# A change to a kernel

A Trainium2 kernel in Tile for eight cores. Each change is traced through the code before it is run; then its result is given, and at the end why.

## The inputs

From the reference program:

~~~python
kernel_name = 'mk_flamingo_gated_d1_seqx_r4_a30753'
~~~

The reference program's inputs, by name, type and shape, before any split over the cores:

~~~text
x: bfloat16 [32, 256, 256]
ctx_1024: bfloat16 [32, 256, 256]
g_xattn: bfloat16 [1]
g_ffn: bfloat16 [1]
L0_xattn_Wq: bfloat16 [256, 1024]
L0_xattn_Wkv: bfloat16 [256, 2048]
L0_xattn_Wout: bfloat16 [1024, 256]
L0_xattn_bout: bfloat16 [256]
L0_ffn_ln1_g: bfloat16 [256]
L0_ffn_ln1_b: bfloat16 [256]
L0_ffn_w1: bfloat16 [1024, 256]
L0_ffn_b1: bfloat16 [1024]
L0_ffn_ln2_g: bfloat16 [1024]
L0_ffn_ln2_b: bfloat16 [1024]
L0_ffn_w2: bfloat16 [256, 1024]
L0_ffn_b2: bfloat16 [256]
~~~

## The kernel

This version passes the check below.

~~~python
import ml_dtypes
import numpy as np
from concourse import mybir
F32 = mybir.dt.float32
BF16 = mybir.dt.bfloat16
FP16 = mybir.dt.float16
AF = mybir.ActivationFunctionType
OP = mybir.AluOpType
AX = mybir.AxisListType
ET = mybir.EngineType
P = 128
D = 256
H = 1024
NT = 8
G = 2
NG = NT // G
MAGIC = 1536.0
LN_EPS = 1e-5
FLOOR = 1e-5
def input_shard_spec():
    cores = ("core_a", "core_b", "hbm")
    return {"x": (cores, None, None), "ctx_1024": (cores, None, None)}
def kernel(tc, ins, outs):
    nc = tc.nc
    out = outs[0]
    ident_bf = nc.inline_tensor(np.eye(P, dtype=ml_dtypes.bfloat16), name="ident_bf")
    ident_hf = nc.inline_tensor(np.eye(P, dtype=np.float16), name="ident_hf")
    x_v = ins["x"][:, :, :].rearrange("b s d -> (b s) d").rearrange("(p j) d -> p j d", p=P)
    c_v = ins["ctx_1024"][:, :, :].rearrange("b s d -> (b s) d").rearrange("(p j) d -> p j d", p=P)
    out_v = (
        out[:, :, :]
        .rearrange("b s d -> (b s) d")
        .rearrange("(r p j) d -> p r (j d)", r=8, p=P)
    )
    with (
        tc.sbuf_pool(name="const", bufs=1) as const,
        tc.sbuf_pool(name="work", bufs=3) as work,
        tc.sbuf_pool(name="xst", bufs=4) as xst,
        tc.sbuf_pool(name="small", bufs=6) as small,
        tc.psum_pool(name="psU", bufs=2) as psU,
        tc.psum_pool(name="psY", bufs=1) as psY,
        tc.psum_pool(name="psX", bufs=1) as psX,
        tc.psum_pool(name="psQ", bufs=1) as psQ,
        tc.psum_pool(name="psO", bufs=1) as psO,
    ):
        idb = const.tile([P, P], BF16, name="idb")
        idh = const.tile([P, P], FP16, name="idh")
        wv = const.tile([P, 2, H], BF16, name="wv")
        wo = const.tile([P, 8, D], BF16, name="wo")
        w1 = const.tile([P, 8 * D], BF16, name="w1")
        w2 = const.tile([P, 2 * H], BF16, name="w2")
        xs = [const.tile([P, G * D], BF16, name=f"xs{g}") for g in range(NG)]
        cs = [const.tile([P, G * D], BF16, name=f"cs{g}") for g in range(NG)]
        b1row = const.tile([1, H], BF16, name="b1row")
        borow = const.tile([1, D], BF16, name="borow")
        bog = const.tile([1, G * D], BF16, name="bog")
        ones1 = const.tile([1, P], BF16, name="ones1")
        onesf = const.tile([P, P], F32, name="onesf")
        b2b = const.tile([P, D], BF16, name="b2b")
        g1b = const.tile([P, G * D], BF16, name="g1b")
        l1b = const.tile([P, G * D], BF16, name="l1b")
        g2b = const.tile([P, H], BF16, name="g2b")
        l2b = const.tile([P, H], BF16, name="l2b")
        gates = const.tile([P, 2], BF16, name="gates")
        def bcast(k):
            return ins[k][:].partition_broadcast(P)
        def half(v, g):
            return v[:, g * G : (g + 1) * G, :].rearrange("p j d -> p (j d)")
        nc.scalar.preload_act_table(AF.Gelu)
        nc.sync.dma_start(idb[:], ident_bf[:])
        nc.scalar.dma_start(gates[:, 0:1], bcast("g_xattn"))
        nc.sync.dma_start(wv[:], ins["L0_xattn_Wkv"][:, H : 2 * H].rearrange("(k p) f -> p k f", p=P))
        nc.scalar.dma_start(wo[:], ins["L0_xattn_Wout"][:, :].rearrange("(k p) f -> p k f", p=P))
        nc.sync.dma_start(cs[0][:], half(c_v, 0))
        nc.sync.dma_start(xs[0][:], half(x_v, 0))
        nc.gpsimd.dma_start(borow[:], ins["L0_xattn_bout"][:].partition_broadcast(1))
        nc.gpsimd.dma_start(idh[:], ident_hf[:])
        nc.sync.dma_start(w1[:].rearrange("p (k f) -> p k f", k=8), ins["L0_ffn_w1"][:, :].rearrange("(k p) f -> p k f", p=P))
        for i in range(G):
            nc.gpsimd.dma_start(g1b[:, i * D : (i + 1) * D], bcast("L0_ffn_ln1_g"))
            nc.gpsimd.dma_start(l1b[:, i * D : (i + 1) * D], bcast("L0_ffn_ln1_b"))
        nc.gpsimd.dma_start(b1row[:], ins["L0_ffn_b1"][:].partition_broadcast(1))
        nc.sync.dma_start(cs[1][:], half(c_v, 1))
        nc.sync.dma_start(xs[1][:], half(x_v, 1))
        nc.gpsimd.dma_start(gates[:, 1:2], bcast("g_ffn"))
        nc.gpsimd.dma_start(b2b[:], bcast("L0_ffn_b2"))
        nc.gpsimd.dma_start(g2b[:], bcast("L0_ffn_ln2_g"))
        nc.gpsimd.dma_start(l2b[:], bcast("L0_ffn_ln2_b"))
        nc.sync.dma_start(w2[:].rearrange("p (k f) -> p k f", k=2), ins["L0_ffn_w2"][:, :].rearrange("(k p) f -> p k f", p=P))
        for g in range(2, NG):
            nc.sync.dma_start(cs[g][:], half(c_v, g))
            nc.sync.dma_start(xs[g][:], half(x_v, g))
        nc.vector.memset(ones1[:], 1.0)
        nc.vector.memset(onesf[:], 1.0)
        mhalf = const.tile([P, G], F32, name="mhalf")
        nc.vector.memset(mhalf[:], -0.5)
        tgx = const.tile([P, 1], F32, name="tgx")
        nc.scalar.activation(tgx[:], gates[:, 0:1], AF.Tanh)
        wvT = const.tile([P, 8, D], BF16, name="wvT")
        for h in range(2):
            pt = (psX if h == 0 else psQ).tile([P, 4, D], BF16, tag="T")
            for i in range(4):
                for c in range(2):
                    n = h * 4 + i
                    nc.tensor.transpose(pt[:, i, c * P : (c + 1) * P], wv[:, c, n * P : (n + 1) * P], idb[:])
            nc.vector.tensor_copy(wvT[:, h * 4 : h * 4 + 4, :], pt[:])
        M = const.tile([P, 2, D], BF16, name="M")
        for c in range(2):
            pm = psO.tile([P, D], F32, tag="O")
            for n in range(8):
                nc.tensor.matmul(pm[:], wvT[:, n, c * P : (c + 1) * P], wo[:, n, :], start=(n == 0), stop=(n == 7))
            nc.scalar.activation(M[:, c, :], pm[:], AF.Copy, scale=tgx[:])
        for i in range(G):
            nc.scalar.activation(bog[:, i * D : (i + 1) * D], borow[:], AF.Copy, scale=tgx[0:1, :])
        def absmean(w, name):
            scr = work.tile([P, 2048], BF16, tag="wscr")
            tot = const.tile([P, 1], F32, name=name + "tot")
            nc.scalar.activation(scr[:], w[:], AF.Abs, accum_out=tot[:])
            ps = psO.tile([P, 1], F32, tag="O")
            nc.tensor.matmul(ps[:], onesf[:], tot[:], start=True, stop=True)
            mean = const.tile([P, 1], F32, name=name + "mean")
            nc.vector.tensor_scalar(mean[:], ps[:], 1.0 / (D * H), FLOOR, OP.mult, OP.max)
            inv = const.tile([P, 1], F32, name=name + "inv")
            nc.vector.reciprocal(inv[:], mean[:])
            return mean, inv
        def ternary(eng, w, inv, name):
            q = const.tile([P, 2048], FP16, name=name + "q")
            eng.tensor_scalar(q[:], w[:], inv[:], MAGIC, OP.mult, OP.add)
            q2 = const.tile([P, 2048], FP16, name=name + "q2")
            eng.tensor_scalar(q2[:], q[:], MAGIC + 1.0, MAGIC - 1.0, OP.min, OP.max)
            return q2
        xT = {}
        xbs = {}
        us = {}
        def xstage(g):
            pct = psX.tile([P, G, 2, P], BF16, tag="T")
            for i in range(G):
                for c in range(2):
                    nc.tensor.transpose(pct[:, i, c, :], cs[g][:, i * D + c * P : i * D + (c + 1) * P], idb[:])
            ctT = xst.tile([P, G, 2, P], BF16, tag="ctT")
            nc.scalar.copy(ctT[:], pct[:])
            py = psY.tile([P, G * D], F32, tag="Y")
            for i in range(G):
                sl = slice(i * D, (i + 1) * D)
                nc.tensor.matmul(py[:, sl], idb[:], xs[g][:, sl], start=True, stop=False)
                nc.tensor.matmul(py[:, sl], ones1[:], bog[:, sl], start=False, stop=False)
                for c in range(2):
                    nc.tensor.matmul(py[:, sl], ctT[:, i, c, :], M[:, c, :], start=False, stop=(c == 1))
            st = small.tile([P, G, 6], F32, tag="st")
            mv = small.tile([P, G, 2], F32, tag="mv")
            for i in range(G):
                nc.vector.bn_stats(st[:, i, :], py[:, i * D : (i + 1) * D])
            for i in range(G):
                nc.vector.bn_aggr(mv[:, i, :], st[:, i, :])
            vv = small.tile([P, G], F32, tag="vv")
            nc.vector.tensor_scalar(vv[:], mv[:, :, 1], 1.0 + LN_EPS, LN_EPS * LN_EPS, OP.mult, OP.add)
            rr = small.tile([P, G], F32, tag="rr")
            nc.gpsimd.tensor_tensor(rr[:], vv[:], mhalf[:], OP.pow)
            xb = xst.tile([P, G * D], F32, tag="xb")
            nc.vector.tensor_tensor(xb[:], py[:], b2g[:], OP.add)
            nmr = small.tile([P, G], F32, tag="nmr")
            nc.vector.scalar_tensor_tensor(nmr[:], mv[:, :, 0], -1.0, rr[:], OP.mult, OP.mult)
            z = xst.tile([P, G * D], BF16, tag="z")
            for i in range(G):
                sl = slice(i * D, (i + 1) * D)
                nc.scalar.activation(z[:, sl], py[:, sl], AF.Identity, bias=nmr[:, i : i + 1], scale=rr[:, i : i + 1])
            z2 = xst.tile([P, G * D], BF16, tag="z2")
            h1 = xst.tile([P, G, D], BF16, tag="h1")
            nc.vector.tensor_tensor(z2[:], z[:], g1b[:], OP.mult)
            nc.vector.tensor_tensor(h1[:].rearrange("p a b -> p (a b)"), z2[:], l1b[:], OP.add)
            am = small.tile([P, G], F32, tag="am")
            nc.vector.tensor_reduce(am[:], h1[:], AX.X, OP.max, apply_absolute_value=True)
            amc = small.tile([P, G], F32, tag="amc")
            nc.vector.tensor_scalar(amc[:], am[:], FLOOR, 1.0 / 127.0, OP.max, OP.mult)
            s1 = small.tile([P, G], F32, tag="s1")
            nc.vector.reciprocal(s1[:], amc[:])
            stp = small.tile([P, G], F32, tag="stp")
            nc.vector.tensor_scalar(stp[:], amc[:], mw1[:], None, OP.mult)
            q1 = xst.tile([P, G, D], FP16, tag="q1")
            hd = xst.tile([P, G, D], BF16, tag="hd")
            for i in range(G):
                nc.gpsimd.tensor_scalar(q1[:, i, :], h1[:, i, :], s1[:, i : i + 1], MAGIC, OP.mult, OP.add)
                nc.gpsimd.tensor_scalar(hd[:, i, :], q1[:, i, :], -MAGIC, stp[:, i : i + 1], OP.add, OP.mult)
            pht = psX.tile([P, G, 2, P], BF16, tag="T")
            for i in range(G):
                for c in range(2):
                    nc.tensor.transpose(pht[:, i, c, :], hd[:, i, c * P : (c + 1) * P], idb[:])
            hT = xst.tile([P, G, 2, P], BF16, tag="hT")
            nc.scalar.copy(hT[:], pht[:])
            xT[g] = hT
            xbs[g] = xb
        def main_a(j):
            g, i = divmod(j, G)
            hT = xT[g]
            pu = psU.tile([P, H], F32, tag="U")
            for f in range(2):
                sl = slice(f * 512, (f + 1) * 512)
                nc.tensor.matmul(pu[:, sl], ones1[:], b1row[:, sl], start=True, stop=False)
                for c in range(2):
                    nc.tensor.matmul(pu[:, sl], hT[:, i, c, :], w1T[:, c, sl], start=False, stop=(c == 1))
            u = work.tile([P, H], BF16, tag="u")
            su = small.tile([P, 2], F32, tag="su")
            nc.scalar.activation(u[:], pu[:], AF.Gelu, accum_out=su[:, 0:1])
            scr = work.tile([P, H], BF16, tag="scr")
            nc.scalar.activation(scr[:], u[:], AF.Square, scale=1.0 / 32.0, accum_out=su[:, 1:2])
            nm2 = small.tile([P, 1], F32, tag="nm2")
            nc.vector.scalar_tensor_tensor(nm2[:], su[:, 0:1], -1.0 / (H * H), su[:, 0:1], OP.mult, OP.mult)
            var = small.tile([P, 1], F32, tag="var")
            nc.vector.tensor_scalar(var[:], nm2[:], su[:, 1:2], 0.0, OP.add, OP.max)
            vae = small.tile([P, 1], F32, tag="vae")
            nc.vector.tensor_scalar(vae[:], var[:], LN_EPS, None, OP.add)
            r2 = small.tile([P, 1], F32, tag="r2")
            nc.gpsimd.tensor_tensor(r2[:], vae[:], mhalf[:, 0:1], OP.pow)
            me = small.tile([P, 1], F32, tag="me")
            nc.vector.tensor_scalar(me[:], su[:, 0:1], 1.0 / H, None, OP.mult)
            t = work.tile([P, H], BF16, tag="t")
            nc.vector.tensor_scalar(t[:], u[:], me[:], r2[:], OP.subtract, OP.mult)
            a = work.tile([P, H], BF16, tag="a")
            nc.gpsimd.tensor_tensor(a[:], t[:], g2b[:], OP.mult)
            c2 = work.tile([P, H], BF16, tag="c2")
            nc.vector.tensor_tensor(c2[:], a[:], l2b[:], OP.add)
            am2 = small.tile([P, 1], F32, tag="am2")
            nc.vector.tensor_reduce(am2[:], c2[:], AX.X, OP.max, apply_absolute_value=True)
            ac2 = small.tile([P, 1], F32, tag="ac2")
            nc.vector.tensor_scalar(ac2[:], am2[:], FLOOR, 1.0 / 127.0, OP.max, OP.mult)
            s2 = small.tile([P, 1], F32, tag="s2")
            nc.vector.reciprocal(s2[:], ac2[:])
            dq = small.tile([P, 1], F32, tag="dq")
            nc.gpsimd.tensor_scalar(dq[:], ac2[:], sc2[:], 1.0, OP.mult, OP.mult)
            q2 = work.tile([P, H], FP16, tag="q2")
            nc.vector.tensor_scalar(q2[:], c2[:], s2[:], MAGIC, OP.mult, OP.add)
            us[j] = (q2, dq)
        def main_b(j):
            g, i = divmod(j, G)
            q2, dq = us.pop(j)
            pq = psQ.tile([P, H], FP16, tag="T")
            for n in range(8):
                nc.tensor.transpose(pq[:, n * P : (n + 1) * P], q2[:, n * P : (n + 1) * P], idh[:])
            qT = work.tile([P, H], BF16, tag="qT")
            nc.scalar.activation(qT[:], pq[:], AF.Copy, bias=-MAGIC)
            po = psO.tile([P, D], F32, tag="O")
            for n in range(8):
                nc.tensor.matmul(po[:], qT[:, n * P : (n + 1) * P], w2T[:, n, :], start=(n == 0), stop=(n == 7))
            nc.vector.scalar_tensor_tensor(mine[j][:], po[:], dq[:], xbs[g][:, i * D : (i + 1) * D], OP.mult, OP.add)
        mine = [const.tile([P, D], BF16, name=f"mine{j}") for j in range(NT)]
        every = [const.tile([P, 8, D], BF16, name=f"every{j}") for j in range(NT)]
        with tc.collective(
            replica_groups=[list(range(8))], shared_outs=[e[:] for e in every], sems=NT
        ) as cc:
            mw1, inv1 = absmean(w1, "w1")
            w1q = ternary(nc.vector, w1, inv1, "w1")
            w1T = const.tile([P, 2, H], BF16, name="w1T")
            for c in range(2):
                pt = psQ.tile([P, H], FP16, tag="T")
                for n in range(8):
                    nc.tensor.transpose(pt[:, n * P : (n + 1) * P], w1q[:, n * D + c * P : n * D + (c + 1) * P], idh[:])
                nc.vector.tensor_scalar(w1T[:, c, :], pt[:], -MAGIC, None, OP.add)
            tgf = const.tile([P, 1], F32, name="tgf")
            nc.scalar.activation(tgf[:], gates[:, 1:2], AF.Tanh)
            b2g = const.tile([P, G * D], F32, name="b2g")
            for i in range(G):
                nc.gpsimd.tensor_scalar(b2g[:, i * D : (i + 1) * D], b2b[:], tgf[:], 1.0, OP.mult, OP.mult)
            xstage(0)
            xstage(1)
            mw2, inv2 = absmean(w2, "w2")
            w2q = ternary(nc.gpsimd, w2, inv2, "w2")
            w2T = const.tile([P, 8, D], BF16, name="w2T")
            for h in range(2):
                pt = psQ.tile([P, 4, D], FP16, tag="T")
                for i in range(4):
                    for c in range(2):
                        n = h * 4 + i
                        nc.tensor.transpose(pt[:, i, c * P : (c + 1) * P], w2q[:, c * H + n * P : c * H + (n + 1) * P], idh[:])
                nc.scalar.activation(w2T[:, h * 4 : h * 4 + 4, :], pt[:], AF.Copy, bias=-MAGIC)
            sc2 = const.tile([P, 1], F32, name="sc2")
            nc.vector.tensor_scalar(sc2[:], mw2[:], tgf[:], None, OP.mult)
            main_a(0)
            main_a(1)
            xstage(2)
            main_a(2)
            main_b(0)
            main_a(3)
            main_b(1)
            xstage(3)
            main_a(4)
            main_b(2)
            main_a(5)
            main_b(3)
            main_a(6)
            main_b(4)
            main_a(7)
            main_b(5)
            main_b(6)
            main_b(7)
            for j in range(NT):
                inc = cc.remote_dma_broadcast_einops(
                    every[j][:], mine[j][:], remote_sem=cc.sems[j], repeat="R p f -> S p R f"
                )
            for j in range(NT):
                cc.wait_inc(cc.sems[j], inc, acquire=[every[j][:]])
                nc.sync.dma_start(out_v[:, :, j * D : (j + 1) * D], every[j][:])
~~~

## The check

Each version is built for the chip and then run in the instruction-level simulator with its race detector on. The run must end, and the outputs must be finite and agree with the reference within bounds. A version can fail by a data race, a semaphore race, a deadlock, NaN or inf, wrong values, a read of memory that it has not written, or a refusal by the build. The simulator fills memory that was never written with NaN and refuses most reads of bytes that still belong to an earlier tile. Tile gives a tile its slot at its first write; tiles of one tag take their slots in the order in which the code first writes them, while other ready work may be reordered; a deadlock over slots is found when the kernel is built.

## Change 1, to the kernel above

~~~diff
--- before.py
+++ after.py
@@ -73,20 +73,20 @@
         nc.scalar.dma_start(wo[:], ins["L0_xattn_Wout"][:, :].rearrange("(k p) f -> p k f", p=P))
         nc.sync.dma_start(cs[0][:], half(c_v, 0))
         nc.sync.dma_start(xs[0][:], half(x_v, 0))
+        nc.scalar.dma_start(w1[:].rearrange("p (k f) -> p k f", k=8), ins["L0_ffn_w1"][:, :].rearrange("(k p) f -> p k f", p=P))
         nc.gpsimd.dma_start(borow[:], ins["L0_xattn_bout"][:].partition_broadcast(1))
         nc.gpsimd.dma_start(idh[:], ident_hf[:])
-        nc.sync.dma_start(w1[:].rearrange("p (k f) -> p k f", k=8), ins["L0_ffn_w1"][:, :].rearrange("(k p) f -> p k f", p=P))
         for i in range(G):
             nc.gpsimd.dma_start(g1b[:, i * D : (i + 1) * D], bcast("L0_ffn_ln1_g"))
             nc.gpsimd.dma_start(l1b[:, i * D : (i + 1) * D], bcast("L0_ffn_ln1_b"))
+        nc.gpsimd.dma_start(gates[:, 1:2], bcast("g_ffn"))
+        nc.gpsimd.dma_start(b2b[:], bcast("L0_ffn_b2"))
         nc.gpsimd.dma_start(b1row[:], ins["L0_ffn_b1"][:].partition_broadcast(1))
         nc.sync.dma_start(cs[1][:], half(c_v, 1))
         nc.sync.dma_start(xs[1][:], half(x_v, 1))
-        nc.gpsimd.dma_start(gates[:, 1:2], bcast("g_ffn"))
-        nc.gpsimd.dma_start(b2b[:], bcast("L0_ffn_b2"))
+        nc.sync.dma_start(w2[:].rearrange("p (k f) -> p k f", k=2), ins["L0_ffn_w2"][:, :].rearrange("(k p) f -> p k f", p=P))
         nc.gpsimd.dma_start(g2b[:], bcast("L0_ffn_ln2_g"))
         nc.gpsimd.dma_start(l2b[:], bcast("L0_ffn_ln2_b"))
-        nc.sync.dma_start(w2[:].rearrange("p (k f) -> p k f", k=2), ins["L0_ffn_w2"][:, :].rearrange("(k p) f -> p k f", p=P))
         for g in range(2, NG):
             nc.sync.dma_start(cs[g][:], half(c_v, g))
             nc.sync.dma_start(xs[g][:], half(x_v, g))
@@ -94,45 +94,77 @@
         nc.vector.memset(onesf[:], 1.0)
         mhalf = const.tile([P, G], F32, name="mhalf")
         nc.vector.memset(mhalf[:], -0.5)
+        epst = const.tile([P, 1], F32, name="epst")
+        nc.vector.memset(epst[:], LN_EPS)
         tgx = const.tile([P, 1], F32, name="tgx")
-        nc.scalar.activation(tgx[:], gates[:, 0:1], AF.Tanh)
+        tgf = const.tile([P, 1], F32, name="tgf")
+        b2g = const.tile([P, G * D], F32, name="b2g")
         wvT = const.tile([P, 8, D], BF16, name="wvT")
-        for h in range(2):
-            pt = (psX if h == 0 else psQ).tile([P, 4, D], BF16, tag="T")
-            for i in range(4):
-                for c in range(2):
-                    n = h * 4 + i
-                    nc.tensor.transpose(pt[:, i, c * P : (c + 1) * P], wv[:, c, n * P : (n + 1) * P], idb[:])
-            nc.vector.tensor_copy(wvT[:, h * 4 : h * 4 + 4, :], pt[:])
         M = const.tile([P, 2, D], BF16, name="M")
-        for c in range(2):
-            pm = psO.tile([P, D], F32, tag="O")
-            for n in range(8):
-                nc.tensor.matmul(pm[:], wvT[:, n, c * P : (c + 1) * P], wo[:, n, :], start=(n == 0), stop=(n == 7))
-            nc.scalar.activation(M[:, c, :], pm[:], AF.Copy, scale=tgx[:])
-        for i in range(G):
-            nc.scalar.activation(bog[:, i * D : (i + 1) * D], borow[:], AF.Copy, scale=tgx[0:1, :])
-        def absmean(w, name):
-            scr = work.tile([P, 2048], BF16, tag="wscr")
-            tot = const.tile([P, 1], F32, name=name + "tot")
-            nc.scalar.activation(scr[:], w[:], AF.Abs, accum_out=tot[:])
+        w1T = const.tile([P, 2, H], BF16, name="w1T")
+        w2T = const.tile([P, 8, D], BF16, name="w2T")
+        sc2 = const.tile([P, 1], F32, name="sc2")
+        def fold_m():
+            nc.scalar.activation(tgx[:], gates[:, 0:1], AF.Tanh)
+            for h in range(2):
+                pt = (psX if h == 0 else psQ).tile([P, 4, D], BF16, tag="T")
+                for i in range(4):
+                    for c in range(2):
+                        n = h * 4 + i
+                        nc.tensor.transpose(pt[:, i, c * P : (c + 1) * P], wv[:, c, n * P : (n + 1) * P], idb[:])
+                nc.vector.tensor_copy(wvT[:, h * 4 : h * 4 + 4, :], pt[:])
+            for i in range(G):
+                nc.scalar.activation(bog[:, i * D : (i + 1) * D], borow[:], AF.Copy, scale=tgx[0:1, :])
+            for c in range(2):
+                pm = (psO if c == 0 else psY).tile([P, D], F32, tag="O" if c == 0 else "Y")
+                for n in range(8):
+                    nc.tensor.matmul(pm[:], wvT[:, n, c * P : (c + 1) * P], wo[:, n, :], start=(n == 0), stop=(n == 7))
+                nc.scalar.activation(M[:, c, :], pm[:], AF.Copy, scale=tgx[:])
+        def ternary(w, name, dst, dst_eng):
+            tot = const.tile([P, 2], F32, name=name + "tot")
+            scr = work.tile([P, H], BF16, tag="scr")
+            nc.scalar.activation(scr[:], w[:, 0:H], AF.Abs, accum_out=tot[:, 0:1])
+            nc.vector.tensor_reduce(tot[:, 1:2], w[:, H:], AX.X, OP.add, apply_absolute_value=True)
             ps = psO.tile([P, 1], F32, tag="O")
-            nc.tensor.matmul(ps[:], onesf[:], tot[:], start=True, stop=True)
+            nc.tensor.matmul(ps[:], onesf[:], tot[:, 0:1], start=True, stop=False)
+            nc.tensor.matmul(ps[:], onesf[:], tot[:, 1:2], start=False, stop=True)
             mean = const.tile([P, 1], F32, name=name + "mean")
             nc.vector.tensor_scalar(mean[:], ps[:], 1.0 / (D * H), FLOOR, OP.mult, OP.max)
             inv = const.tile([P, 1], F32, name=name + "inv")
             nc.vector.reciprocal(inv[:], mean[:])
-            return mean, inv
-        def ternary(eng, w, inv, name):
             q = const.tile([P, 2048], FP16, name=name + "q")
-            eng.tensor_scalar(q[:], w[:], inv[:], MAGIC, OP.mult, OP.add)
             q2 = const.tile([P, 2048], FP16, name=name + "q2")
-            eng.tensor_scalar(q2[:], q[:], MAGIC + 1.0, MAGIC - 1.0, OP.min, OP.max)
-            return q2
-        xT = {}
-        xbs = {}
-        us = {}
-        def xstage(g):
+            for f in range(2):
+                sl = slice(f * H, (f + 1) * H)
+                nc.vector.tensor_scalar(q[:, sl], w[:, sl], inv[:], MAGIC, OP.mult, OP.add)
+                nc.vector.tensor_scalar(q2[:, sl], q[:, sl], MAGIC + 1.0, MAGIC - 1.0, OP.min, OP.max)
+            return q2, mean
+        def w1_prep():
+            w1q, mean = ternary(w1, "w1", None, None)
+            pts = [(psQ if c == 0 else psX).tile([P, H], FP16, tag="T", name=f"w1p{c}") for c in range(2)]
+            for n in range(8):
+                for c in range(2):
+                    nc.tensor.transpose(pts[c][:, n * P : (n + 1) * P], w1q[:, n * D + c * P : n * D + (c + 1) * P], idh[:])
+            nc.vector.tensor_scalar(w1T[:, 0, :], pts[0][:], -MAGIC, None, OP.add)
+            nc.scalar.activation(w1T[:, 1, :], pts[1][:], AF.Copy, bias=-MAGIC)
+            return mean
+        def w2_prep_a():
+            w2q, mean = ternary(w2, "w2", None, None)
+            nc.vector.tensor_scalar(sc2[:], mean[:], tgf[:], None, OP.mult)
+            return w2q
+        def w2_prep_b(w2q):
+            for h in range(2):
+                pt = psQ.tile([P, 4, D], FP16, tag="T")
+                for i in range(4):
+                    for c in range(2):
+                        n = h * 4 + i
+                        nc.tensor.transpose(pt[:, i, c * P : (c + 1) * P], w2q[:, c * H + n * P : c * H + (n + 1) * P], idh[:])
+                if h == 0:
+                    nc.scalar.activation(w2T[:, 0:4, :], pt[:], AF.Copy, bias=-MAGIC)
+                else:
+                    nc.vector.tensor_scalar(w2T[:, 4:8, :], pt[:], -MAGIC, None, OP.add)
+        xS = {}
+        def x_pe(g):
             pct = psX.tile([P, G, 2, P], BF16, tag="T")
             for i in range(G):
                 for c in range(2):
@@ -146,6 +178,9 @@
                 nc.tensor.matmul(py[:, sl], ones1[:], bog[:, sl], start=False, stop=False)
                 for c in range(2):
                     nc.tensor.matmul(py[:, sl], ctT[:, i, c, :], M[:, c, :], start=False, stop=(c == 1))
+            xS[g] = py
+        def x_early(g):
+            py = xS[g]
             st = small.tile([P, G, 6], F32, tag="st")
             mv = small.tile([P, G, 2], F32, tag="mv")
             for i in range(G):
@@ -164,6 +199,9 @@
             for i in range(G):
                 sl = slice(i * D, (i + 1) * D)
                 nc.scalar.activation(z[:, sl], py[:, sl], AF.Identity, bias=nmr[:, i : i + 1], scale=rr[:, i : i + 1])
+            xS[g] = (z, xb)
+        def x_late(g, eng):
+            z, xb = xS[g]
             z2 = xst.tile([P, G * D], BF16, tag="z2")
             h1 = xst.tile([P, G, D], BF16, tag="h1")
             nc.vector.tensor_tensor(z2[:], z[:], g1b[:], OP.mult)
@@ -179,48 +217,67 @@
             q1 = xst.tile([P, G, D], FP16, tag="q1")
             hd = xst.tile([P, G, D], BF16, tag="hd")
             for i in range(G):
-                nc.gpsimd.tensor_scalar(q1[:, i, :], h1[:, i, :], s1[:, i : i + 1], MAGIC, OP.mult, OP.add)
-                nc.gpsimd.tensor_scalar(hd[:, i, :], q1[:, i, :], -MAGIC, stp[:, i : i + 1], OP.add, OP.mult)
+                eng.tensor_scalar(q1[:, i, :], h1[:, i, :], s1[:, i : i + 1], MAGIC, OP.mult, OP.add)
+                eng.tensor_scalar(hd[:, i, :], q1[:, i, :], -MAGIC, stp[:, i : i + 1], OP.add, OP.mult)
+            xS[g] = (hd, xb)
+        def x_tr(g):
+            hd, xb = xS[g]
             pht = psX.tile([P, G, 2, P], BF16, tag="T")
             for i in range(G):
                 for c in range(2):
                     nc.tensor.transpose(pht[:, i, c, :], hd[:, i, c * P : (c + 1) * P], idb[:])
             hT = xst.tile([P, G, 2, P], BF16, tag="hT")
             nc.scalar.copy(hT[:], pht[:])
-            xT[g] = hT
-            xbs[g] = xb
-        def main_a(j):
+            xS[g] = (hT, xb)
+        S = {}
+        def mm1(j):
+            if j >= NT:
+                return
             g, i = divmod(j, G)
-            hT = xT[g]
+            hT = xS[g][0]
             pu = psU.tile([P, H], F32, tag="U")
             for f in range(2):
                 sl = slice(f * 512, (f + 1) * 512)
                 nc.tensor.matmul(pu[:, sl], ones1[:], b1row[:, sl], start=True, stop=False)
                 for c in range(2):
                     nc.tensor.matmul(pu[:, sl], hT[:, i, c, :], w1T[:, c, sl], start=False, stop=(c == 1))
+            S[j] = pu
+        def gelu(j):
+            pu = S[j]
             u = work.tile([P, H], BF16, tag="u")
             su = small.tile([P, 2], F32, tag="su")
             nc.scalar.activation(u[:], pu[:], AF.Gelu, accum_out=su[:, 0:1])
             scr = work.tile([P, H], BF16, tag="scr")
             nc.scalar.activation(scr[:], u[:], AF.Square, scale=1.0 / 32.0, accum_out=su[:, 1:2])
-            nm2 = small.tile([P, 1], F32, tag="nm2")
-            nc.vector.scalar_tensor_tensor(nm2[:], su[:, 0:1], -1.0 / (H * H), su[:, 0:1], OP.mult, OP.mult)
-            var = small.tile([P, 1], F32, tag="var")
-            nc.vector.tensor_scalar(var[:], nm2[:], su[:, 1:2], 0.0, OP.add, OP.max)
+            S[j] = (u, su)
+        def stats(j):
+            u, su = S[j]
+            me = small.tile([P, 1], F32, tag="me")
+            nc.vector.tensor_scalar(me[:], su[:, 0:1], 1.0 / H, None, OP.mult)
+            nm = small.tile([P, 1], F32, tag="nm")
+            nc.vector.scalar_tensor_tensor(nm[:], me[:], me[:], epst[:], OP.mult, OP.subtract)
             vae = small.tile([P, 1], F32, tag="vae")
-            nc.vector.tensor_scalar(vae[:], var[:], LN_EPS, None, OP.add)
+            nc.vector.tensor_scalar(vae[:], su[:, 1:2], nm[:], LN_EPS, OP.subtract, OP.max)
             r2 = small.tile([P, 1], F32, tag="r2")
             nc.gpsimd.tensor_tensor(r2[:], vae[:], mhalf[:, 0:1], OP.pow)
-            me = small.tile([P, 1], F32, tag="me")
-            nc.vector.tensor_scalar(me[:], su[:, 0:1], 1.0 / H, None, OP.mult)
+            S[j] = (u, me, r2)
+        def norm(j):
+            u, me, r2 = S[j]
             t = work.tile([P, H], BF16, tag="t")
             nc.vector.tensor_scalar(t[:], u[:], me[:], r2[:], OP.subtract, OP.mult)
             a = work.tile([P, H], BF16, tag="a")
             nc.gpsimd.tensor_tensor(a[:], t[:], g2b[:], OP.mult)
+            S[j] = a
+        def addb(j):
             c2 = work.tile([P, H], BF16, tag="c2")
-            nc.vector.tensor_tensor(c2[:], a[:], l2b[:], OP.add)
+            nc.vector.tensor_tensor(c2[:], S[j][:], l2b[:], OP.add)
+            S[j] = c2
+        def amax(j):
             am2 = small.tile([P, 1], F32, tag="am2")
-            nc.vector.tensor_reduce(am2[:], c2[:], AX.X, OP.max, apply_absolute_value=True)
+            nc.vector.tensor_reduce(am2[:], S[j][:], AX.X, OP.max, apply_absolute_value=True)
+            S[j] = (S[j], am2)
+        def quant(j):
+            c2, am2 = S[j]
             ac2 = small.tile([P, 1], F32, tag="ac2")
             nc.vector.tensor_scalar(ac2[:], am2[:], FLOOR, 1.0 / 127.0, OP.max, OP.mult)
             s2 = small.tile([P, 1], F32, tag="s2")
@@ -229,73 +286,89 @@
             nc.gpsimd.tensor_scalar(dq[:], ac2[:], sc2[:], 1.0, OP.mult, OP.mult)
             q2 = work.tile([P, H], FP16, tag="q2")
             nc.vector.tensor_scalar(q2[:], c2[:], s2[:], MAGIC, OP.mult, OP.add)
-            us[j] = (q2, dq)
-        def main_b(j):
-            g, i = divmod(j, G)
-            q2, dq = us.pop(j)
+            S[j] = (q2, dq)
+        def trq(j):
+            q2, dq = S[j]
             pq = psQ.tile([P, H], FP16, tag="T")
             for n in range(8):
                 nc.tensor.transpose(pq[:, n * P : (n + 1) * P], q2[:, n * P : (n + 1) * P], idh[:])
             qT = work.tile([P, H], BF16, tag="qT")
             nc.scalar.activation(qT[:], pq[:], AF.Copy, bias=-MAGIC)
+            S[j] = (qT, dq)
+        def mm2(j):
+            qT, dq = S[j]
             po = psO.tile([P, D], F32, tag="O")
             for n in range(8):
                 nc.tensor.matmul(po[:], qT[:, n * P : (n + 1) * P], w2T[:, n, :], start=(n == 0), stop=(n == 7))
-            nc.vector.scalar_tensor_tensor(mine[j][:], po[:], dq[:], xbs[g][:, i * D : (i + 1) * D], OP.mult, OP.add)
+            S[j] = (po, dq)
+        def fin(j):
+            g, i = divmod(j, G)
+            po, dq = S[j]
+            nc.vector.scalar_tensor_tensor(mine[j][:], po[:], dq[:], xS[g][1][:, i * D : (i + 1) * D], OP.mult, OP.add)
         mine = [const.tile([P, D], BF16, name=f"mine{j}") for j in range(NT)]
         every = [const.tile([P, 8, D], BF16, name=f"every{j}") for j in range(NT)]
-        with tc.collective(
-            replica_groups=[list(range(8))], shared_outs=[e[:] for e in every], sems=NT
-        ) as cc:
-            mw1, inv1 = absmean(w1, "w1")
-            w1q = ternary(nc.vector, w1, inv1, "w1")
-            w1T = const.tile([P, 2, H], BF16, name="w1T")
-            for c in range(2):
-                pt = psQ.tile([P, H], FP16, tag="T")
-                for n in range(8):
-                    nc.tensor.transpose(pt[:, n * P : (n + 1) * P], w1q[:, n * D + c * P : n * D + (c + 1) * P], idh[:])
-                nc.vector.tensor_scalar(w1T[:, c, :], pt[:], -MAGIC, None, OP.add)
-            tgf = const.tile([P, 1], F32, name="tgf")
-            nc.scalar.activation(tgf[:], gates[:, 1:2], AF.Tanh)
-            b2g = const.tile([P, G * D], F32, name="b2g")
-            for i in range(G):
-                nc.gpsimd.tensor_scalar(b2g[:, i * D : (i + 1) * D], b2b[:], tgf[:], 1.0, OP.mult, OP.mult)
-            xstage(0)
-            xstage(1)
-            mw2, inv2 = absmean(w2, "w2")
-            w2q = ternary(nc.gpsimd, w2, inv2, "w2")
-            w2T = const.tile([P, 8, D], BF16, name="w2T")
-            for h in range(2):
-                pt = psQ.tile([P, 4, D], FP16, tag="T")
-                for i in range(4):
-                    for c in range(2):
-                        n = h * 4 + i
-                        nc.tensor.transpose(pt[:, i, c * P : (c + 1) * P], w2q[:, c * H + n * P : c * H + (n + 1) * P], idh[:])
-                nc.scalar.activation(w2T[:, h * 4 : h * 4 + 4, :], pt[:], AF.Copy, bias=-MAGIC)
-            sc2 = const.tile([P, 1], F32, name="sc2")
-            nc.vector.tensor_scalar(sc2[:], mw2[:], tgf[:], None, OP.mult)
-            main_a(0)
-            main_a(1)
-            xstage(2)
-            main_a(2)
-            main_b(0)
-            main_a(3)
-            main_b(1)
-            xstage(3)
-            main_a(4)
-            main_b(2)
-            main_a(5)
-            main_b(3)
-            main_a(6)
-            main_b(4)
-            main_a(7)
-            main_b(5)
-            main_b(6)
-            main_b(7)
-            for j in range(NT):
-                inc = cc.remote_dma_broadcast_einops(
+        def ok(j):
+            return 0 <= j < NT
+        with (
+            tc.collective(replica_groups=[list(range(8))], shared_outs=[e[:] for e in every], sems=NT) as cc,
+            tc.manual_schedule(engines={ET.PE, ET.Activation, ET.DVE, ET.Pool}),
+        ):
+            incs = {}
+            def send(j):
+                incs[j] = cc.remote_dma_broadcast_einops(
                     every[j][:], mine[j][:], remote_sem=cc.sems[j], repeat="R p f -> S p R f"
                 )
+            fold_m()
+            x_pe(0)
+            mw1 = None
+            nc.scalar.activation(tgf[:], gates[:, 1:2], AF.Tanh)
+            for i in range(G):
+                nc.gpsimd.tensor_scalar(b2g[:, i * D : (i + 1) * D], b2b[:], tgf[:], 1.0, OP.mult, OP.mult)
+            x_early(0)
+            mw1 = w1_prep()
+            x_late(0, nc.vector)
+            x_tr(0)
+            x_pe(1)
+            mm1(0)
+            x_early(1)
+            for k in range(NT + 3):
+                j1, j2 = k - 1, k - 2
+                early = {1: 2, 3: 3}.get(k)
+                late = {0: 1, 2: 2, 4: 3}.get(k)
+                if ok(k):
+                    gelu(k)
+                if early:
+                    x_pe(early)
+                if ok(j2):
+                    trq(j2)
+                mm1(k + 1) if late is None else None
+                if early:
+                    x_early(early)
+                if late:
+                    x_late(late, nc.gpsimd)
+                if k == 0:
+                    w2q = w2_prep_a()
+                if ok(j1):
+                    addb(j1)
+                if ok(k):
+                    stats(k)
+                if ok(j1):
+                    amax(j1)
+                if ok(k):
+                    norm(k)
+                if ok(j1):
+                    quant(j1)
+                if late:
+                    x_tr(late)
+                    mm1(k + 1)
+                if k == 0:
+                    w2_prep_b(w2q)
+                if ok(j2):
+                    mm2(j2)
+                    fin(j2)
+                if ok(j2 - 1):
+                    send(j2 - 1)
+            send(NT - 1)
             for j in range(NT):
-                cc.wait_inc(cc.sems[j], inc, acquire=[every[j][:]])
+                cc.wait_inc(cc.sems[j], incs[j], acquire=[every[j][:]])
                 nc.sync.dma_start(out_v[:, :, j * D : (j + 1) * D], every[j][:])
~~~

### Trace

1. The hunks in order:
- Loads: `w1` moves from the sync to the scalar queue. `gates[:, 1:2]`, `b2b` and `w2` are issued earlier. Tiles and sources are unchanged.
- Setup: new `epst` [P,1] F32. `tgf`, `b2g`, `w1T`, `w2T` and `sc2` are created early. The fold becomes `fold_m`, with its second `pm` in psY tag Y. `absmean` merges into `ternary`, with `tot` [P,2] and tag `scr`; tag `wscr` goes.
- `w1_prep` uses psQ and psX tag T; `w2_prep_a` and `w2_prep_b` use psO and psQ.
- `xstage` splits into `x_pe`, `x_early`, `x_late`, `x_tr`, passing state through `xS[g]`.
- `main_a` and `main_b` split into `mm1`, `gelu`, `stats`, `norm`, `addb`, `amax`, `quant`, `trq`, `mm2`, `fin`, through `S[j]`. The variance arithmetic is rewritten.
- The end: `tc.manual_schedule` over PE, Activation, DVE and Pool. A loop `for k in range(NT + 3)`; `send(j)` inside it and once after it; `incs[j]` replaces `inc`.

2. Moved loads. Each moved `dma_start` still precedes its readers in the code: `w1` before `w1_prep`, `gates[:, 1:2]` before the `tgf` activation, `b2b` before `b2g`, `w2` before `w2_prep_a`. All are plain same-dtype copies, which the scalar queue can carry, and Tile supplies their waits.

3. `fold_m`. Does the second `pm` in psY clash with `py`? It is [P,256] F32, 1 KiB, read by the `M[:, c, :]` activation before `x_pe(0)` writes `py`. Banks: psU 2 × 4 KiB is four, plus psY, psX, psQ and psO at one each, eight in all. That exactly fills PSUM.

4. `ternary`. `tot[:, 0:1]` comes from Activation and `tot[:, 1:2]` from `tensor_reduce`; both are F32. Two matmuls, `start=True, stop=False` and then `start=False, stop=True`, form one group over [P,1]. The Trainium skill's PSUM page says the first matmul of a group clears the bits and the rest add. The mean is the same sum split in halves. `q` and `q2` are filled over both halves before the transposes.

5. `w1_prep`. `pts[0]` is psQ tag T, free once `wvT` was copied; `pts[1]` is psX tag T, free once `ctT` of group 0 was copied. They are different banks, so interleaving them is harmless. `mw1` is read in `x_late`; `mw1 = w1_prep()` runs before `x_late(0, nc.vector)`, so `mw1[:]` names a tile.

6. Variance. `nm` = me·me − 1e-5. `vae` = (Σu²/1024 − nm) max 1e-5 = max(var + eps, eps), which equals the old max(var, 0) + eps. `epst` is set by memset before use, and both DVE inputs start at partition 0.

7. With fixed engine order, can a tile's first write precede the last read of the tile holding its slot?
- psY: `x_pe(1)` follows `x_early(0)`; `x_pe(2)` at k=1 follows `x_early(1)`; `x_pe(3)` at k=3 follows `x_early(2)`. Each old `py` is finished.
- psU: `mm1(k+1)` comes after `gelu(k)`, against two slots.
- psQ: `w2_prep_b` empties both tiles at k=0; `trq` first runs at k=2.
- psO: `mm2(j2)` is followed at once by `fin(j2)`.
- work: `q2` of j is written at k=j+1 and read at j+2, with three slots. `a` spans one trip; `c2` and `qT` stay within one.
- xst has four slots per tag and four groups.
No slot needs a later release.

8. State hand-over by hand.
- k=0: `gelu(0)`, `x_late(1)`, `w2_prep_a`, `stats(0)`, `norm(0)`, `x_tr(1)`, `mm1(1)` with group 0.
- k=1: `gelu(1)`, `x_pe(2)`, `mm1(2)` with group 1, whose `xS[1]` already holds `hT`; then `quant(0)` with `sc2` ready.
- k=3: `mm1(4)` needs group 2, transposed at k=2.
- k=5: `mm1(6)` needs group 3, transposed at k=4.
- At each trip `S[j]` has the shape its reader unpacks. `mm1(8)` and above return by `if j >= NT`.

9. The sends. Are they exactly one per j? The guard is `if ok(j2 - 1): send(j2 - 1)` with `j2 = k - 2`, so j = k − 3. k=2 gives −1, skipped. k=3 gives `send(0)`; a middle trip, k=6, gives `send(3)`; k=9 gives `send(6)`. `range(NT + 3)` runs to k=10, where j2 = 8 and j2 − 1 = 7, and `ok(7)` holds: `send(7)`. After the loop stands `send(NT - 1)`, which is `send(7)` once more. Nothing guards it: `incs[7]` is simply overwritten.

10. What follows for semaphore 7. Every core broadcasts `mine[7]` twice into `every[7]`, both with `remote_sem=cc.sems[7]`. The receiver has one `cc.wait_inc(cc.sems[7], incs[7], ...)`, with the amount returned by a single broadcast. Two broadcasts from eight cores raise it by twice the amount that any one broadcast set contributes. The wait can therefore be met by a mixture: both sends of fast cores while a slow core has sent none, or all first sends. No line consumes the second set, so its increments arrive unordered with the wait. The Trainium skill's DMA page describes this hazard when transfers in flight share one semaphore: a later one's increments fill the count before the earlier has landed.

11. Is there a data conflict as well? After the wait, `nc.sync.dma_start(out_v[...], every[7][:])` reads bytes that a peer's second broadcast may still be writing. The values are equal, so the numbers alone might survive, but the access is unordered. Local Tile edges on `every[7]` order the sending core's own instructions; they do not make a receiver wait for the peers' second set. How the builder's `wait_inc` counts internally is not printed; a count of both sends would need it to know of the overwritten increment.

12. Remaining places. Sends 0 to 6 are single and match `incs[j]`. SBUF shrinks: `wscr` (3 × 4 KiB) is removed against a few bytes for `epst` and `tot`. The removed `main_a`/`main_b` calls carry no explicit waits.

13. Weighing. Arithmetic, slots and order close. The double `send(7)` is certain on every core, because k=10 and the trailing call both execute. The ambiguous wait on `cc.sems[7]` should be met first, as a semaphore race; the overlap on `every[7]` as a data race ranks second. The forecast is failure by a semaphore race.

Verdict before the run: it fails with a semaphore race (chance of passing: 7 in 100).

### Result

The version failed with a data race.

~~~text
concourse.bass_interp.WorkerRaceCondition: Worker process crashed during simulation: 1 (exit code 1), 2 (exit code 1), 3 (exit code 1), 4 (exit code 1), 5 (exit code 1), 6 (exit code 1), 7 (exit code 1), 8 (exit code 1)
Worker 1 raised bass_rust.RaceCondition: Multi-core race on every7_201: prior op issued by core 0, current op issued by core 0 (detected on core 0)
WRITE(every7_201) without proper synchronization with prior op WRITE(every7_201) that updates collective_7_88 to 2, but this WRITE only waited on collective_7_88 >= 0.
Prior Instruction I-1023 :  PL RemoteDMABroadcastHostgenTriggerAnt wait:S[DVE_88]>=159 out=[dt.bfloat16@every7_201_set:[[2048, 128], [1, 2048]]] in=[dt.bfloat16@mine7_193_set:[[256, 128], [1, 256]]] contiguous_bytes=512 remote_sem=108 remote_sem_name=collective_7_88 local_sem_update=SyncUpdate(sync_type='semaphore', id=109, ant_name='DMAHOSTGEN0_88', update_mode='sem-add-imm', update_value=16, update_reg=None) src_stride_d=0 src_stride_i=262144 src_stride_j=0 dst_stride_s=512 dst_stride_i=262144 dst_stride_j=0 dim_i=128 dim_j=1 dst_shared=False cce=0 cce_dtype=0 replica_group_size=8 port_peer_ [cut]
Current Instruction I-1024 :  PL RemoteDMABroadcastHostgenTriggerAnt wait:S[DMAHOSTGEN0_88]>=48 out=[dt.bfloat16@every7_201_set:[[2048, 128], [1, 2048]]] in=[dt.bfloat16@mine7_193_set:[[256, 128], [1, 256]]] contiguous_bytes=512 remote_sem=108 remote_sem_name=collective_7_88 local_sem_update=SyncUpdate(sync_type='semaphore', id=130, ant_name='DMAHOSTGEN1_88', update_mode='sem-add-imm', update_value=16, update_reg=None) src_stride_d=0 src_stride_i=262144 src_stride_j=0 dst_stride_s=512 dst_stride_i=262144 dst_stride_j=0 dim_i=128 dim_j=1 dst_shared=False cce=0 cce_dtype=0 replica_group_size=8 p [cut]
Prior Instruction Traceback:
File "kernel.py", line 370, in kernel
send(j2 - 1)
File "kernel.py", line 318, in send
incs[j] = cc.remote_dma_broadcast_einops(
~~~

## Trying a fix

Steps 9 to 11 found it: at k=10 `send(j2 - 1)` is `send(7)`, and `send(NT - 1)` after the loop repeats it. The message's prior I-1023 and current I-1024, both from core 0, write `every7_201` and raise `collective_7_88`; the second waited only for >= 0. Dropping the trailing call leaves one.

~~~diff
--- before.py
+++ after.py
@@ -369,5 +369,4 @@
                 if ok(j2 - 1):
                     send(j2 - 1)
-            send(NT - 1)
             for j in range(NT):
                 cc.wait_inc(cc.sems[j], incs[j], acquire=[every[j][:]])
~~~

The loop sends j = k - 3 for k = 3 to 10, so each of the eight buffers gets one broadcast, each `incs[j]` is set once, and every `wait_inc` counts all increments on its semaphore. The final send still follows `fin(7)` at k=9. The remaining risk is a fault hidden by the early stop: the fixed engine order, slots held across trips, or the rewritten variance. Tracing these found nothing wrong, so a pass is likely. Chance of passing: 91 in 100.

The patched version passed the check.

The run confirms that one `send(7)` suffices and that no other fault stops the check; the patched version was not run on a chip. The patch cures the fault: the second write is gone, and each slot has one push. It gives up nothing of the change, since the loop still sends each j after its `fin(j)`. "Steps 9 to 11 found it" is too wide: step 9 found the double send, but steps 10 and 11 name other conflicts than the write pair reported.

## Why change 1 failed

The case turns on this rule, which comes from the message: when two instructions push to the same bytes, the second must wait for the first one's remote increment, even when the same core issues both. The second send's printed wait is on a local semaphore, `DMAHOSTGEN0_88`, and does not supply that order. `wait_inc` stands after both sends and makes later users of the buffer wait.

Before the change the sends stood in one loop, `for j in range(NT):`, after all the computing, so each buffer was pushed once and no second write needed an order.

On a chip both pushes carry the same finished bytes of `mine[7]`, so the reported overlap of one core's two writes would not by itself change them, and no printed line shows a wrong result. The doubled count is a real hazard all the same: each push adds 2 to every receiver's semaphore, so two sends from each of four cores make the 16 that the output read waits for, while the slices of the other four cores may not have landed.

The trace in hindsight. Step 9 found the double send, but step 13 ranked a semaphore race first. Step 10 considered only the receiver's wait and step 11 only the output read against a peer's late write; neither asked what orders a core's own second write after its first. No wait on `cc.sems[7]` stands between the two calls, so the write pair is met at the second send, ahead of the output read.

Step 10 also speaks of `cc.wait_inc` itself as the wait that is "met"; by default it executes nothing and makes later users of `every[7][:]` wait. Step 11's remark that local edges order the sending core's own instructions does not reach the remote landing: the message shows a wait of only >= 0 on the collective semaphore.

Step 3's "exactly fills PSUM" and step 9's counts hold. The doubled increments of step 10 are absent from the patched version too.

To carry over. When sends move into a pipelined loop and a tail call remains, run the last trip to count the sends per slot; for two sends to one buffer, check first what orders the second write after the first.
